# A change to a kernel

A Trainium2 kernel in raw Bass. Each change is traced through the code before it is run; then its result is given, and at the end why.

## The inputs

From the reference program:

~~~python
kernel_name = 'mk_recurrent_d2_jaxref_r8_12aa4e'
~~~

The reference program's inputs, by name, type and shape:

~~~text
L0_attn_x: float32 [1, 2048, 128]
L0_attn_Wq: float32 [128, 128]
L0_attn_bq: float32 [128]
L0_attn_Wk: float32 [128, 32]
L0_attn_bk: float32 [32]
L0_attn_Wv: float32 [128, 32]
L0_attn_bv: float32 [32]
L0_attn_ln_g: float32 [128]
L0_attn_ln_b: float32 [128]
L0_attn_Wo: float32 [128, 128]
L0_attn_bo: float32 [128]
L0_ffn_gate_W: float32 [128, 8]
L0_ffn_W1: float32 [8, 128, 64]
L0_ffn_b1: float32 [8, 64]
L0_ffn_W2: float32 [8, 64, 128]
L0_ffn_b2: float32 [8, 128]
L0_ffn_Ws1: float32 [128, 64]
L0_ffn_bs1: float32 [64]
L0_ffn_Ws2: float32 [64, 128]
L0_ffn_bs2: float32 [128]
L0_ffn_route_scale: float32 []
L1_attn_Wq: float32 [128, 128]
L1_attn_bq: float32 [128]
L1_attn_Wk: float32 [128, 128]
L1_attn_bk: float32 [128]
L1_attn_Wv: float32 [128, 128]
L1_attn_bv: float32 [128]
L1_attn_Wo: float32 [128, 128]
L1_attn_bo: float32 [128]
L1_ffn_router_w: float32 [64, 128]
L1_ffn_w_gate: float32 [64, 128, 96]
L1_ffn_w_up: float32 [64, 128, 96]
L1_ffn_w_down: float32 [64, 96, 128]
L1_ffn_ws_gate_up: float32 [128, 192]
L1_ffn_ws_down: float32 [96, 128]
~~~

## The kernel

This version passes the check below. Parts that the changes do not touch are left out, as marked.

~~~python
import numpy as np
import concourse.bass as bass
from concourse import mybir
from contextlib import ExitStack
FP32 = mybir.dt.float32
BF16 = mybir.dt.bfloat16
I32 = mybir.dt.int32
U32 = mybir.dt.uint32
ALU = mybir.AluOpType
ACT = mybir.ActivationFunctionType
AX = mybir.AxisListType
P = 128
T = 2048
D = 128
NT = T // P
CH = 512
NC = T // CH
TPC = CH // P
H = 16
HD = D // H
KV0 = 4
NG = 4
HPG = H // NG
VW = HD + 1
E0, F0 = 8, 64
E1, F1, TOPK, CAP = 64, 96, 8, 64
NJ = E1 // 2
JB = 4
ROUNDS = CAP // 8
EPT = P // 8
QPR = E1 // EPT
MP = NT // 2
UB = 4
NPW = 3
NU = H * NC * MP
V2 = VW * VW
LN_EPS = 1e-5
MASKED = -1e30
YAT_TOP = 1.1
YAT_A = 2.1 * 2.1
YAT_B = 2 * 2.1 - YAT_TOP
IN_SHAPES = {
# ... lines 43 to 50 left out
def two_layers(nc, ins, out, scratch, lin, slot_out):
    ctx = ExitStack()
    with ctx:
        def sb(name, shape, dt=FP32):
            return ctx.enter_context(nc.sbuf_tensor(name, shape, dt))
        def sem(name):
            return ctx.enter_context(nc.semaphore(name))
        bank = [ctx.enter_context(nc.psum_tensor(f"bank{i}", [P, CH], FP32)) for i in range(4)]
        pair_bank = [ctx.enter_context(nc.psum_tensor(f"pair_bank{i}", [P, 2, CH], FP32)) for i in range(2)]
        X = sb("X", [P, NT, D])
        XN = sb("XN", [P, NT, D])
        XNT = sb("XNT", [P, T])
        QFT = sb("QFT", [P, H // 2, T], BF16)
        KFT = sb("KFT", [P, H // 2, T], BF16)
        Q32 = sb("Q32", [P, NT, D])
        K32 = sb("K32", [P, NT, D])
        VA = sb("VA", [P, NT, H * VW + 32 - VW])
        WORK = sb("WORK", [P, 2, HPG * 2 * CH])
        SG = sb("SG", [P, NT, D])
        AO = Q32
# ... lines 71 to 84 left out
        OT = nrm[:, 0:2, :]
# ... lines 86 to 103 left out
        GC = sb("GC", [1, H * VW])
        work = WORK[:, :, :].rearrange("p a b -> p (a b)")
        workb = work.bitcast(BF16)
        QF = workb[:, 0:8192].rearrange("p (b t n) -> p b t n", b=2, t=TPC)
        KF = workb[:, 8192:16384].rearrange("p (b t n) -> p b t n", b=2, t=TPC)
        NM = E0 * F0 // P + 1
# ... lines 110 to 112 left out
        HT = lambda c, m: ht_slots[c % 2 * NM + m]
        MF = sb("MF", [P, TPC, 2, P], BF16)
        MX = sb("MX", [P, 2, HPG * TPC, NC])
# ... lines 116 to 119 left out
        xn = XN[:].rearrange("p t n -> p (t n)")
        split_rest = [XN[:, 0:2 * TPC, :], XNT[:, 0:2 * CH].rearrange("p (t n) -> p t n", n=D)]
        PW = work[:, 0:NPW * UB * CH].rearrange("p (b u n) -> p b u n", b=NPW, u=UB)
        NUM = work[:, NPW * UB * CH:].rearrange("p (t h n) -> p t h n", t=NT, h=H)
        DEN = nrm[:, 3, 0:NT * H].rearrange("p (t h) -> p t h", h=H)
        TS = nrm[0:V2, 0:2, :]
        a0, a1, a2 = np.cumsum([0, 2 * CH, 2 * TPC * V2]).tolist()
        UCOPY = XNT[:, a0:a1].rearrange("p (b n) -> p b n", b=2)
        TT = XNT[:, a1:a2].rearrange("p (b n) -> p b n", b=2)
        MM = xn[:, 0:2 * MP * V2].rearrange("p (b m n) -> p b m n", b=2, m=MP)
        MT = xn[:, 2 * MP * V2:3 * MP * V2].rearrange("p (m n) -> p m n", m=MP)
        LROW = iota[:, 0:H * V2].rearrange("p (h n) -> p h n", h=H)
        LG, RP, MK, EX = (work[:, T + i * NT * E1:T + (i + 1) * NT * E1].rearrange("p (t e) -> p t e", t=NT) for i in range(4))
        MX8 = sb("MX8", [P, NT, 8])
        SC = work[0:E1, NJ * (D + E1):NJ * (D + E1) + T]
        IOD = work[0:E1, 0:T]
        TK = sb("TK", [E1, CAP])
        TOK = sb("TOK", [P, NJ])
        IDX = sb("IDX", [P, NJ], I32)
        WS = sb("WS", [P, NJ])
        WT = sb("WT", [E1, CAP])
        AR = sb("AR", [E1, 2, EPT, 8])
# ... lines 142 to 146 left out
        CODE = early_qft[:, 0:NT * E1].rearrange("p (t e) -> p t e", e=E1)
        VALID = early_qft[:, NT * E1:2 * NT * E1].rearrange("p (t e) -> p t e", e=E1)
        MKB = early_qft[:, 2 * NT * E1:2 * NT * E1 + NT * E1 // 2].bitcast(BF16).rearrange("p (t e) -> p t e", e=E1)
        GPD = TOPK // 2
        GY = wgu0[:].rearrange("p (b k n) -> p b k n", b=3, k=GPD)
        WSEL = work[:, NJ * (D + E1):NJ * (D + E1) + ROUNDS * E1].rearrange("p (r q a) -> p r q a", r=ROUNDS, q=QPR)
        YW = XNT[:, 2 * CH:4 * CH].rearrange("p (b j n) -> p b j n", b=2, j=JB)
        SQ = work[:, NJ * (D + E1) + T // 2:NJ * (D + E1) + T // 2 + CH]
        GX = work[:, 0:NJ * (D + E1)].rearrange("p (j n) -> p j n", j=NJ)
        XBT = KFT[:, :, :].rearrange("p a b -> p (a b)").bitcast(FP32)[:, 0:NJ * P].rearrange("p (j n) -> p j n", j=NJ)
        HH = XN[:].rearrange("p t n -> p (t n)")[0:F1, :].rearrange("p (b n) -> p b n", b=4)
        SHH = SG[:].rearrange("p t n -> p (t n)")[0:F1, :]
        later_kft = KFT[:, :, :].rearrange("p a b -> p (a b)").bitcast(FP32)[:, NJ * P:2 * NJ * P]
        later_qft = QFT[:, :, :].rearrange("p a b -> p (a b)").bitcast(FP32)[:, H // 4 * T - 2 * 2 * JB * D:]
        NGU, NDN = 2 * 2 * JB * F1, 2 * JB * D
        wgu = [m.rearrange("p (w h j f) -> p w h j f", w=2, h=2, j=JB) for m in (
            wgu0[:], later_kft[:, 0:NGU], later_kft[:, NGU:2 * NGU])]
        wdn = [m[0:F1].rearrange("p (h j n) -> p h j n", h=2, j=JB) for m in (
            later_qft[:, 0:NDN], later_qft[:, NDN:2 * NDN], later_kft[:, 2 * NGU:2 * NGU + NDN])]
        def sems(*names):
            return {n: sem(n) for n in names}
        S = sems(
            "consts", "selectors", "dve_step", "pool_step", "out_stored",
            "moe_rows_out", "linear_out", "linear_in")
        weights_in = [sem(f"weights_in{c}") for c in range(3)]
        x_in = [sem(f"x_in{c}") for c in range(NC)]
        gu_in = [sem(f"gate_up_in{c}") for c in range(3)]
        dn_in = [sem(f"down_in{c}") for c in range(3)]
        y_stored = [sem(f"y_stored{c}") for c in range(2)]
        outputs_in = [sem(f"outputs_in{c}") for c in range(3)]
        gathered = [sem(f"gathered{c}") for c in range(ROUNDS)]
        L = [
# ... lines 179 to 184 left out
        F = sems("gates_psum", "sig_ready", "gates_ready", "gateT_psum", "gateT_ready", "h_psum", "h_act",
                 "gsel_psum", "h_gated", "ffn_silu")
        M = sems("max_scores", "max_done", "minus_max", "mT_psum", "m_rows_a", "m_rows_b")
        R = sems("logits_psum", "logits_evac", "shifted", "exp_ready", "route_ready", "maskT_psum", "score_ready",
# ... lines 189 to 191 left out
        Y = sems("distances", "copied", "product", "logs", "inverse", "sums", "sums_evac", "sumsT", "sumsT_evac",
# ... lines 193 to 200 left out
        NJB = NJ // JB
        WEIGHTS = [
# ... lines 203 to 216 left out
        STEPS = [(c, g) for c in range(NC) for g in range(NG)]
        def causal_units(c):
            full = [[(2 * m, 0, CH), (2 * m + 1, CH, CH)] for m in range(TPC * c // 2)]
            b = TPC * c
            return full + [[(b, 0, CH), (b + 1, CH, CH - P), (b + 3, 2 * CH - P, P)], [(b + 2, 0, CH - 2 * P)]]
        def yat_units(c):
            return [[(2 * m, 0, CH), (2 * m + 1, CH, CH)] for m in range(NT // 2)]
        UNITS = [causal_units, yat_units]
        KSTEPS = [[(n, k) for n, (c, g) in enumerate(STEPS) for k in range(len(UNITS[l](c)))] for l in range(2)]
        width_of = lambda unit: unit[-1][1] + unit[-1][2]
        N_KSTEPS = [len(k) for k in KSTEPS]
        def scores(l, ks):
            return HPG * ks
        MAXIMA = [[(hd, i, kc) for hd in range(HPG) for i in range(TPC) for kc in range(c + 1)] for c, g in STEPS]
        MAX_BASE = np.cumsum([0] + [len(m) for m in MAXIMA]).tolist()
        PIECES = (("logits", 0), ("logits", 1), ("values", 0), ("values", 1), ("logits", 2), ("values", 2),
                  ("logits", 3), ("values", 3))
        NPC = len(PIECES)
        KS_WIDTH = [width_of(UNITS[0](STEPS[n][0])[k]) for n, k in KSTEPS[0]]
        PIECE_WIDTH = [KS_WIDTH[ks] if what == "logits" else KS_WIDTH[max(ks - 1, 0)]
                       for ks in range(len(KSTEPS[0])) for what, _ in PIECES]
        FIRST_KS = [ks for ks, (n, k) in enumerate(KSTEPS[0]) if k == 0] + [len(KSTEPS[0])]
        def maxima_plan():
            plan, done, first = [], MAX_BASE[1], 0
            for n in range(len(STEPS) - 1):
                end = NPC * (FIRST_KS[n + 1] - 1) + 2
                total, at = sum(PIECE_WIDTH[first:end]), 0
                for piece in range(first, end):
                    at += PIECE_WIDTH[piece]
                    plan.append(MAX_BASE[n + 1] + len(MAXIMA[n + 1]) * at // total)
                first = end
            return plan + [MAX_BASE[-1]] * (NPC * len(KSTEPS[0]) - len(plan))
        MAX_PLAN = maxima_plan()
        MAX_OF = [(n, i) for n, m in enumerate(MAXIMA) for i in range(len(m))]
        SPLIT_AFTER = (3, 5)
        REFINE_AFTER, SCALE_AFTER, RANKS_AFTER, SHARED_AFTER, LINEAR_AFTER = 0, 1, 1, (4, 5), 6
        hidden_step = lambda c, m: NM * c + m + max(0, c - 1)
        down_step = lambda c: NM * min(c + 2, NC) + c
        H_STEPS = down_step(NC - 1) + 1
        ACT_KEYS = (1, 2)
# ... lines 257 to 272 left out
            def store_outputs(b):
                sp.wait_ge(R["y_weighted"], b + 1)
                for h in range(2):
                    sp.dma_start(slot_out_rows[:, h * NJ + b * JB:h * NJ + (b + 1) * JB, :],
                                 YW[h * CAP:(h + 1) * CAP, b % 2]).then_inc(y_stored[b % 2], 16)
# ... lines 278 to 303 left out
        def _(pool):
            n_pool = [0]
            def step(ins_):
                n_pool[0] += 1
                ins_.then_inc(S["pool_step"], 1)
                pool.wait_ge(S["pool_step"], n_pool[0])
# ... lines 310 to 422 left out
            def pair_matrices(h):
                if h >= 1:
                    pool.wait_ge(Y["matrices"], h)
                if h >= 2:
                    pool.wait_ge(Y["sums"], NC * MP * (h - 1))
                V3 = VA[:, :, h * VW:(h + 1) * VW].rearrange("p (m b) j -> p m b j", b=2)
                K3 = K32[:, :, h * HD:(h + 1) * HD].rearrange("p (m b) i -> p m b i", b=2)
# ... lines 430 to 435 left out
                step(last)
                pool.tensor_tensor(MM[:, h % 2], MM[:, h % 2], MT, ALU.add).then_inc(Y["matrices"], 1)
            def combine(i):
                h, c = divmod(i, NC)
# ... lines 440 to 450 left out
                pool.tensor_tensor(NUM[:, ts, h, :], t_[:, :, 0, 0:HD], t_[:, :, HD, 0:HD], ALU.add)
                pool.tensor_tensor(DEN[:, ts, h], t_[:, :, 0, HD], t_[:, :, HD, HD], ALU.add).then_inc(Y["combined"], 1)
            def gather_outputs(i):
                t, half = divmod(i, 2)
                for k in range(GPD):
                    pool.indirect_dma_start(
                        out=GY[:, i % 3, k, :], out_offset=None, in_=slot_out[:, :],
                        in_offset=bass.IndirectOffsetOnAxis(ap=slot_rows[:, t, half * GPD + k:half * GPD + k + 1].bitcast(U32), axis=0),
                    ).then_inc(outputs_in[i % 3], 16)
            def add_outputs(i):
                t = i // 2
                pool.wait_ge(outputs_in[i % 3], 16 * GPD * (i // 3 + 1))
                step(pool.tensor_tensor(GY[:, i % 3, 0:2], GY[:, i % 3, 0:2], GY[:, i % 3, 2:4], ALU.add))
                step(pool.tensor_tensor(GY[:, i % 3, 0], GY[:, i % 3, 0], GY[:, i % 3, 1], ALU.add))
                step(pool.tensor_tensor(SG[:, t, :], SG[:, t, :], GY[:, i % 3, 0], ALU.add))
# ... lines 466 to 483 left out
        def _(act):
            def norm(l):
                act.wait_ge(L[l]["var_ready"], 1)
                act.activation(nrm[:, 1, 0:NT], nrm[:, 0, 0:NT], ACT.Sqrt).then_inc(L[l]["std_ready"], 1)
                for c in range(NC):
                    act.wait_ge(L[l]["xnT_psum"], c + 1)
                    act.copy(XNT[:, c * CH:(c + 1) * CH], bank[c % 2][:]).then_inc(L[l]["xnT_ready"], 1)
            def evacuate_qkv(l, scale, nk, tiles, src_of):
                for t in tiles:
                    src = src_of(t)
                    act.wait_ge(L[l]["proj_psum"], t + 1)
                    act.activation(Q32[:, t, :], src[:, 0:D], ACT.Copy, scale=scale)
                    act.copy(K32[:, t, 0:nk * HD], src[:, D:D + nk * HD])
                    act.copy(VA[:, t, 0:nk * VW].rearrange("p (h n) -> p h n", n=VW)[:, :, 0:HD],
                             src[:, D + nk * HD:D + 2 * nk * HD].rearrange("p (h n) -> p h n", n=HD)).then_inc(L[l]["qkv_evac"], 1)
            def evacuate_features(l, c):
                for t in range(c * TPC, (c + 1) * TPC):
                    act.wait_ge(L[l]["featT_psum"], t + 1)
                    src = pair_bank[t % 2][:, 0, :].bitcast(BF16).rearrange("p (a n) -> p a n", n=P)
                    last = act.copy(QFT[:, :, t * P:(t + 1) * P], src)
                    if l == 1 and c in ACT_KEYS:
                        last = act.copy(KFT[:, :, t * P:(t + 1) * P],
                                        pair_bank[t % 2][:, 1, :].bitcast(BF16).rearrange("p (a n) -> p a n", n=P))
                    last.then_inc(L[l]["qfeat_evac"], 1)
            def duplicates(c):
                act.wait_ge(L[1]["staged"], c + 1)
                q = QF[:, c % 2].rearrange("p t (h n) -> p (t h) n", n=64)
                act.copy(q[:, :, 16:24], q[:, :, 8:16])
                act.copy(q[:, :, 32:40], q[:, :, 8:16]).then_inc(N1["dup_queries"], 1)
            norm(0)
            act.wait_ge(F["gates_psum"], 1)
# ... lines 515 to 518 left out
            for c in range(NC):
                act.wait_ge(F["gateT_psum"], c + 1)
                act.copy(gateT[0:E0, c * CH:(c + 1) * CH], bank[c % 2][0:E0, :]).then_inc(F["gateT_ready"], 1)
            def ffn_out(c):
                i = down_step(c)
                act.wait_ge(F["h_psum"], i + 1)
                act.copy(SG[:, c * TPC:(c + 1) * TPC, :], bank[i % 2][:].rearrange("p (t n) -> p t n", n=D)).then_inc(F["h_act"], 1)
            for c in range(NC + 1):
                for m in range(NM if c < NC else 0):
# ... lines 528 to 532 left out
                if c >= 1:
                    ffn_out(c - 1)
                    evacuate_features(0, c - 1)
            act.preload_act_table_set("natural_log_exp_and_others")
            def m_rows(n):
                c, g = STEPS[n]
                act.wait_ge(M["mT_psum"], n + 1)
                src = bank[3][:, :].bitcast(BF16).rearrange("p (a n) -> p a n", n=CH)
                act.copy(QFT[0:2, 2 * g:2 * g + 2, c * CH:(c + 1) * CH], src[0:2]).then_inc(M["m_rows_a"], 1)
            m_rows(0)
            for ks, (n, k) in enumerate(KSTEPS[0]):
                c, g = STEPS[n]
                w = width_of(UNITS[0](c)[k])
                for hd in range(HPG):
                    if hd == 3 and k == len(UNITS[0](c)) - 1 and n + 1 < len(STEPS):
                        m_rows(n + 1)
                    u = HPG * ks + hd
                    act.wait_ge(L[0]["scores"], u + 1)
                    if ks >= 2 and hd == 0:
                        act.wait_ge(L[0]["sums"], ks - 1)
                    act.activation(WORK[:, ks % 2, hd * 2 * CH:hd * 2 * CH + w],
                                   pair_bank[u % 2][:].rearrange("p a b -> p (a b)")[:, 0:w],
                                   ACT.Exp).then_inc(L[0]["probs"], 1)
            def end_layer(l):
                for c in range(NC):
                    act.wait_ge(L[l]["lnT_psum"], c + 1)
                    if l == 0:
                        act.activation(XNT[:, c * CH:(c + 1) * CH], bank[c % 2][:], ACT.Identity, bias=ln_b[:],
                                       scale=ln_g[:]).then_inc(L[l]["lnT_ready"], 1)
                    else:
                        act.copy(XNT[:, c * CH:(c + 1) * CH], bank[c % 2][:]).then_inc(L[l]["lnT_ready"], 1)
            act.wait_ge(L[0]["ao_ready"], len(STEPS) + 1)
            act.activation(nrm[:, 1, 0:NT], nrm[:, 0, 0:NT], ACT.Sqrt).then_inc(L[0]["std_ready"], 1)
            act.activation(SG[:], SG[:], ACT.Silu).then_inc(F["ffn_silu"], 1)
            end_layer(0)
            norm(1)
            for b in range(2):
                act.wait_ge(R["logits_psum"], b + 1)
                act.copy(LG[:, 8 * b:8 * b + 8, :], bank[b][:].rearrange("p (t e) -> p t e", e=E1)).then_inc(R["logits_evac"], 1)
            pair_side = lambda t: pair_bank[t % 2][:, 0, :]
            evacuate_qkv(1, 1.0, H, range(0, 8), pair_side)
# ... lines 574 to 576 left out
            def shared_silu(c):
                act.wait_ge(R["sh_psum"], c + 1)
                if c >= 2:
                    act.wait_ge(R["sh_ready"], c - 1)
                act.activation(HH[:, c % 2, :], pair_bank[c % 2][0:F1, 0, :], ACT.Silu).then_inc(R["sh_silu"], 1)
# ... lines 582 to 584 left out
            for b in range(NJB):
                act.wait_ge(R["xbT_psum"], b + 1)
                act.copy(XBT[:, b * JB:(b + 1) * JB, :].rearrange("p j n -> p (j n)"), bank[2 + b % 2][:]).then_inc(R["xbT_ready"], 1)
            shared_silu(2)
            shared_silu(3)
            act.wait_ge(N1["qk_sq"], 1)
            act.activation(nrm[:, 1, :], nrm[:, 0, :], ACT.Sqrt).then_inc(N1["qk_norm"], 1)
            for b in range(NJB):
# ... lines 593 to 598 left out
                if b >= 2:
                    act.wait_ge(R["y_psum"], b - 1)
                act.copy(HH[:, 2 + b % 2, :], pair_bank[b % 2][0:F1, 1, :]).then_inc(R["silu_ready"], 1)
                if b == SPLIT_AFTER[0] + 2:
                    duplicates(0)
                if b in SHARED_AFTER:
                    for c in range(2 * SHARED_AFTER.index(b), 2 * SHARED_AFTER.index(b) + 2):
                        act.wait_ge(R["shared_psum"], c + 1)
                        act.copy(SG[:, c * TPC:(c + 1) * TPC, :], bank[c % 2][:].rearrange("p (t n) -> p t n", n=D)).then_inc(R["shared_evac"], 1)
            duplicates(1)
            for c in range(NC):
# ... lines 610 to 613 left out
            def evacuate_pair_sums(i):
                act.wait_ge(Y["sums"], MP * (i + 1))
                if i >= 2:
                    act.wait_ge(Y["sumsT"], i - 1)
                act.copy(TS[:, i % 2, :], bank[i % 2][0:V2, :]).then_inc(Y["sums_evac"], 1)
            def evacuate_transposed(i):
                act.wait_ge(Y["sumsT"], i + 1)
                if i >= 2:
                    act.wait_ge(Y["combined"], i - 1)
                act.copy(TT[:, i % 2, :], bank[2 + i % 2][:, 0:TPC * V2]).then_inc(Y["sumsT_evac"], 1)
            NB = NU // UB
            BPI = MP // UB
# ... lines 626 to 643 left out
        def _(dve):
            n_dve = [0]
            def step(ins_):
                n_dve[0] += 1
                ins_.then_inc(S["dve_step"], 1)
                dve.wait_ge(S["dve_step"], n_dve[0])
            def inverse_std(l, ready_sem, ready_value, first):
                n = NT
                dve.wait_ge(ready_sem, ready_value)
                refine(n, 0.0)
            def refine(n, add):
                v, s, r, y = (nrm[:, i, 0:n] for i in range(4))
                step(dve.tensor_scalar(s, s, 1e-30, None, ALU.max))
                step(dve.reciprocal(r, s))
                step(dve.tensor_tensor(y, v, r, ALU.mult))
                step(dve.tensor_tensor(y, y, s, ALU.add))
                step(dve.tensor_scalar(y, y, 0.5, add, ALU.mult, ALU.add))
                step(dve.reciprocal(y, y))
            def stats(src, l, c):
                for t in range(c * TPC, (c + 1) * TPC):
                    last = dve.bn_stats(st[:, t, :], src[:, t, :])
                step(last)
                for t in range(c * TPC, (c + 1) * TPC):
                    last = dve.bn_aggr(mv[:, t, :], st[:, t, :])
                step(last)
            def layernorm(l, src, dst, var_sem, std_wait, done_sem):
                step(dve.tensor_scalar(nrm[:, 0, 0:NT], mv[:, :, 1], LN_EPS, None, ALU.add))
                dve.sem_inc(var_sem, 1)
                dve.wait_ge(L[l]["std_ready"], std_wait)
                refine(NT, 0.0)
                for t in range(NT):
                    last = dve.tensor_scalar(dst[:, t, :], src[:, t, :], mv[:, t, 0:1], nrm[:, 3, t:t + 1],
                                             ALU.subtract, ALU.mult)
                    if t % TPC == TPC - 1:
                        last.then_inc(done_sem, 1)
# ... lines 679 to 700 left out
            def evacuate_kfeatures(l, nk, c):
                for t in range(c * TPC, (c + 1) * TPC):
                    dve.wait_ge(L[l]["featT_psum"], t + 1)
                    src = pair_bank[t % 2][:, 1, :].bitcast(BF16)[:, 0:nk * 64].rearrange("p (a n) -> p a n", n=P)
                    if l == 0:
                        dve.tensor_copy(KFT[0:64, 0:nk:2, t * P:(t + 1) * P], src[0:64])
                        dve.tensor_copy(KFT[64:128, 1:nk:2, t * P:(t + 1) * P], src[64:128]).then_inc(L[l]["kfeat_evac"], 1)
                    else:
                        dve.tensor_copy(KFT[:, 0:nk // 2, t * P:(t + 1) * P], src).then_inc(L[l]["kfeat_evac"], 1)
# ... lines 710 to 728 left out
            dve.tensor_tensor(gatew[:], small[:, :, 16:24],
                              nrm[:, 1, 0:NT].unsqueeze(2).to_broadcast([P, NT, E0]), ALU.mult).then_inc(F["gates_ready"], 1)
            dve.wait_ge(L[0]["qkv_evac"], NT)
            for c in range(NC):
                for m in range(NM - 1):
                    i = (NM - 1) * c + m
                    dve.wait_ge(F["h_act"], hidden_step(c, m) + 1)
                    dve.wait_ge(F["gsel_psum"], i + 1)
                    dve.tensor_tensor(HT(c, m), HT(c, m), bank[2 + i % 2][:], ALU.mult).then_inc(F["h_gated"], 1)
                split_features(0, KV0, c)
                if c >= 1:
                    evacuate_kfeatures(0, KV0, c - 1)
            evacuate_kfeatures(0, KV0, NC - 1)
            def maxima(lo, hi):
                for u in range(lo, hi):
                    n, i = MAX_OF[u]
                    hd, qt, kc = MAXIMA[n][i]
                    c, g = STEPS[n]
                    w = CH if kc < c else (qt + 1) * P
                    dve.wait_ge(M["max_scores"], u + 1)
                    dve.reduce_max(MX[:, n % 2, hd * TPC + qt, kc:kc + 1], bank[u % 2][:, 0:w], AX.X).then_inc(M["max_done"], 1)
            def minus_max(n):
                c, g = STEPS[n]
                dve.wait_ge(M["max_done"], MAX_BASE[n + 1])
                m32 = small[:, 0, 0:16]
                m3 = m32.rearrange("p (a b) -> p a b", a=HPG)
                step(dve.tensor_reduce(m32, MX[:, n % 2, :, 0:c + 1], axis=AX.X, op=ALU.max))
                step(dve.tensor_scalar(m32, m32, -1.0, None, ALU.mult))
                if n >= 1:
                    dve.wait_ge(M["mT_psum"], n)
                hi = MF[:].rearrange("p t a (e n) -> p (a e) t n", n=64)
                step(dve.tensor_copy(hi[:, :, :, 0], m3))
                dve.tensor_tensor(hi[:, :, :, 1], m3, hi[:, :, :, 0], ALU.subtract).then_inc(M["minus_max"], 1)
            def max_rows(n):
                c, g = STEPS[n]
                dve.wait_ge(M["mT_psum"], n + 1)
                src = bank[3][:, :].bitcast(BF16).rearrange("p (a n) -> p a n", n=CH)
                dve.tensor_copy(QFT[64:66, 2 * g:2 * g + 2, c * CH:(c + 1) * CH], src[64:66]).then_inc(M["m_rows_b"], 1)
            def evacuate_sums(l, n):
                dve.wait_ge(L[l]["sums"], sum(1 for m, _ in KSTEPS[l] if m <= n))
                if n >= 2:
                    dve.wait_ge(L[l]["sumsT"], n - 1)
                dve.tensor_copy(OT[:, n % 2, :], bank[2][:]).then_inc(L[l]["sums_evac"], 1)
            def normalize(l, n):
                c, g = STEPS[n]
                dve.wait_ge(L[l]["sumsT"], n + 1)
                src = bank[3][:].rearrange("p (t h n) -> p t h n", t=TPC, n=32)
                den = small[:, 1, 0:16].rearrange("p (t h) -> p t h", t=TPC)
                if l == 0:
                    step(dve.reciprocal(den, src[:, :, :, HD]))
                else:
                    step(dve.tensor_scalar(den, src[:, :, :, HD], 1e-6, None, ALU.add))
                    step(dve.reciprocal(den, den))
                dst = AO[:, c * TPC:(c + 1) * TPC, g * 32:(g + 1) * 32].rearrange("p t (h n) -> p t h n", n=HD)
                dve.tensor_tensor(dst, src[:, :, :, 0:HD], den.unsqueeze(3).to_broadcast([P, TPC, HPG, HD]),
                                  ALU.mult).then_inc(L[l]["ao_ready"], 1)
            maxima(0, MAX_BASE[1])
            minus_max(0)
            max_rows(0)
            for n in range(len(STEPS) + 1):
                first = NPC * FIRST_KS[n]
                done = MAX_PLAN[first - 1] if n >= 1 else MAX_BASE[1]
                if n < len(STEPS):
                    maxima(done, MAX_PLAN[first + NPC - 2])
                if n >= 1:
                    evacuate_sums(0, n - 1)
                if n < len(STEPS):
                    maxima(MAX_PLAN[first + NPC - 2], MAX_PLAN[first + NPC])
                if n >= 1:
                    normalize(0, n - 1)
                if n == len(STEPS) - 1:
                    dve.wait_ge(L[0]["ao_ready"], n)
                    for c in range(NC - 1):
                        stats(AO, 0, c)
                if n + 1 < len(STEPS):
                    last = NPC * (FIRST_KS[n + 1] - 1)
                    maxima(MAX_PLAN[first + NPC], MAX_BASE[n + 2])
# ... lines 806 to 809 left out
            def add_branches(l):
                for c in range(NC):
                    ts = slice(c * TPC, (c + 1) * TPC)
                    dve.wait_ge(L[l]["y_psum"], c + 1)
                    dve.tensor_tensor(AO[:, ts, :], bank[2 + c % 2][:].rearrange("p (t n) -> p t n", n=D), SG[:, ts, :],
                                      ALU.mult).then_inc(L[l]["y_used"], 1)
                    dve.wait_ge(L[l]["y_used"], c + 1)
                    dve.tensor_tensor(X[:, ts, :], X[:, ts, :], AO[:, ts, :], ALU.add).then_inc(L[l]["x_done"], 1)
                    if l == 0:
                        dve.wait_ge(L[0]["x_done"], c + 1)
                        stats(X, 1, c)
            dve.wait_ge(L[0]["ao_ready"], len(STEPS))
            stats(AO, 0, NC - 1)
            layernorm(0, AO, AO, L[0]["ao_ready"], 2, L[0]["ao_ready"])
# ... lines 824 to 828 left out
            def squares():
                dve.wait_ge(L[1]["qkv_evac"], NT)
                for i, src in enumerate(flat):
                    for c in range(NC):
                        at = i * n1 + c * TPC * H
                        step(dve.tensor_tensor(SQ, src[:, c * CH:(c + 1) * CH], src[:, c * CH:(c + 1) * CH], ALU.mult))
                        step(dve.tensor_reduce(nrm[:, 0, at:at + TPC * H], SQ.rearrange("p (a n) -> p a n", n=HD), axis=AX.X, op=ALU.add))
                dve.sem_inc(N1["qk_sq"], 1)
            def scale_queries_keys():
                for i, (src, sign) in enumerate(zip(flat, (1.0, -1.0))):
                    s3 = src.rearrange("p (a n) -> p a n", n=HD)
                    dve.scalar_tensor_tensor(s3, s3, sign, nrm[:, 3, i * n1:(i + 1) * n1].unsqueeze(2).to_broadcast([P, n1, HD]),
                                             ALU.mult, ALU.mult).then_inc(N1["qk_scaled"], 1)
                dve.wait_ge(N1["qk_scaled"], 2)
            def find_slot_rows():
                for half in range(2):
                    ts = slice(half * NT // 2, (half + 1) * NT // 2)
                    rank = bank[half][:].rearrange("p (t e) -> p t e", e=E1)
                    dve.wait_ge(R["rank_psum"], half + 1)
                    dve.scalar_tensor_tensor(VALID[:, ts], rank, CAP + 0.5, MKB[:, ts], ALU.is_le, ALU.mult)
                    step(dve.tensor_tensor(CODE[:, ts], rank, expert_base[:].unsqueeze(1).to_broadcast([P, NT // 2, E1]), ALU.add))
                    step(dve.tensor_tensor(CODE[:, ts], CODE[:, ts], VALID[:, ts], ALU.mult))
                for t in range(NT):
                    last = dve.max(MX8[:, t, :], CODE[:, t, :])
                step(last)
                dve.tensor_copy(slot_rows[:], MX8[:]).then_inc(R["rows_ready"], 1)
# ... lines 855 to 860 left out
            step(last)
            dve.tensor_tensor(EX, LG, MX8[:, :, 0:1].to_broadcast([P, NT, E1]), ALU.subtract).then_inc(R["shifted"], 1)
            step(dve.tensor_tensor(MK, LG, RP, ALU.not_equal))
            dve.wait_ge(R["exp_ready"], 1)
            step(dve.tensor_tensor(EX, EX, MK, ALU.mult))
            step(dve.tensor_reduce(nrm[:, 0, 0:NT], EX, axis=AX.X, op=ALU.add))
            step(dve.reciprocal(nrm[:, 1, 0:NT], nrm[:, 0, 0:NT]))
            dve.tensor_tensor(EX, EX, nrm[:, 1, 0:NT].unsqueeze(2).to_broadcast([P, NT, E1]), ALU.mult).then_inc(R["route_ready"], 1)
            dve.wait_ge(S["selectors"], 1)
            step(dve.tensor_scalar(IOD, iota[0:E1, :], -1.0, float(T), ALU.mult, ALU.add))
# ... lines 871 to 875 left out
            def round_indices(r):
                dve.wait_ge(R["slotT_psum"], r + 1)
                cols = slice(r * QPR, (r + 1) * QPR)
                step(dve.tensor_scalar(TOK[:, cols], bank[r % 2][:, 0:QPR], -1.0, float(T), ALU.mult, ALU.add))
                dve.tensor_scalar(IDX[:, cols], TOK[:, cols], float(T - 1), None, ALU.min).then_inc(R["idx_ready"], 1)
            for r in range(ROUNDS):
                step(dve.max(TK[:, 8 * r:8 * r + 8], SC))
                dve.tensor_tensor(AR[:, r % 2], TK[:, 8 * r:8 * r + 8].unsqueeze(1).to_broadcast([E1, EPT, 8]), expert_row[:],
                                  ALU.mult).then_inc(R["slots_ready"], 1)
                if r < ROUNDS - 1:
                    step(dve.match_replace(SC, TK[:, 8 * r:8 * r + 8], SC, 0.0))
# ... lines 887 to 889 left out
            for c in range(NC):
# ... lines 891 to 893 left out
                dve.tensor_tensor(SHH[:, c * CH:(c + 1) * CH], pair_bank[c % 2][0:F1, 1, :],
                                  HH[:, c % 2, :], ALU.mult).then_inc(R["sh_ready"], 1)
            for r in range(ROUNDS):
                dve.wait_ge(gathered[r], 16 * QPR)
# ... lines 898 to 906 left out
            for b in range(NJB):
# ... lines 908 to 910 left out
                dve.tensor_tensor(YW[:, b % 2], bank[2 + b % 2][:].rearrange("p (j n) -> p j n", n=D),
                                  WS[:, b * JB:(b + 1) * JB].unsqueeze(2).to_broadcast([P, JB, D]), ALU.mult).then_inc(R["y_weighted"], 1)
                if b == REFINE_AFTER:
                    dve.wait_ge(N1["qk_norm"], 1)
# ... lines 915 to 922 left out
            dve.tensor_copy(G32[:], bank[0][:, 0:H * VW])
            dve.tensor_scalar(GC[:], bank[1][0:1, 0:H * VW], -YAT_B, None, ALU.mult).then_inc(N1["g_ready"], 1)
            for c in range(NC):
                if c not in ACT_KEYS:
                    evacuate_kfeatures(1, H, c)
                if c + 2 < NC:
                    split_features(1, H, c + 2)
            for u in range(NU):
                dve.wait_ge(Y["distances"], u + 1)
                if u % UB == 0 and u // UB >= NPW:
                    dve.wait_ge(Y["sums"], UB * (u // UB - NPW + 1))
                dve.tensor_copy(UCOPY[:, u % 2, :], pair_bank[u % 2][:, 1, :]).then_inc(Y["copied"], 1)
                dve.wait_ge(Y["copied"], u + 1)
                dve.tensor_tensor(PW[:, (u // UB) % NPW, u % UB, :], pair_bank[u % 2][:, 0, :], UCOPY[:, u % 2, :],
                                  ALU.mult).then_inc(Y["product"], 1)
            dve.wait_ge(Y["combined"], NU // MP)
            step(dve.tensor_scalar(DEN, DEN, 1e-6, None, ALU.add))
            step(dve.reciprocal(DEN, DEN))
            dve.tensor_tensor(AO[:].rearrange("p t (h n) -> p t h n", n=HD), NUM,
                              DEN.unsqueeze(3).to_broadcast([P, NT, H, HD]), ALU.mult).then_inc(L[1]["ao_ready"], 1)
            dve.wait_ge(R["z_silu"], 1)
            add_branches(1)
        @block.tensor
        def _(pe):
            def transpose_tiles(src, c, dst):
                for i in range(TPC):
                    last = pe.transpose(dst[:, i * P:(i + 1) * P], src[:, c * TPC + i, :], ident[:])
                return last
            def norm(l):
                for c in range(NC):
                    pe.wait_ge(L[l]["xn_ready"], c + 1)
                    if c >= 2:
                        pe.wait_ge(L[l]["xnT_ready"], c - 1)
                    transpose_tiles(XN, c, bank[c % 2]).then_inc(L[l]["xnT_psum"], 1)
            def project(l, w, b, n):
                pe.wait_ge(L[l]["xnT_ready"], NC)
                for t in range(NT):
                    if t >= 2:
                        pe.wait_ge(L[l]["qkv_evac"], t - 1)
                    o = bank[t % 2] if l == 0 else pair_bank[t % 2][:, 0, :]
                    pe.matmul(o[:, 0:n], XNT[:, t * P:(t + 1) * P], w[:], start=True, stop=False)
                    pe.matmul(o[:, 0:n], first_row[:], b[:], start=False, stop=True).then_inc(L[l]["proj_psum"], 1)
            def features(l, nk, chunk):
                for t in range(chunk * TPC, (chunk + 1) * TPC):
# ... lines 967 to 998 left out
            def hidden(c):
                for m in range(NM):
# ... lines 1001 to 1004 left out
                    w = w1[:, m * P:(m + 1) * P] if m < NM - 1 else ws1[:]
                    pe.matmul(bank[i % 2][0:rows, :], w, XNT[:, c * CH:(c + 1) * CH], start=True, stop=True).then_inc(F["h_psum"], 1)
                    if m < NM - 1:
                        j = (NM - 1) * c + m
                        if j >= 2:
                            pe.wait_ge(F["h_gated"], j - 1)
                        pe.matmul(bank[2 + j % 2][:], gsel[:, m, :], gateT[:, c * CH:(c + 1) * CH], start=True, stop=True).then_inc(F["gsel_psum"], 1)
            def down(c):
                pe.wait_ge(F["h_gated"], (NM - 1) * (c + 1))
# ... lines 1014 to 1057 left out
            def unit_sums(ks, quarter):
# ... lines 1059 to 1062 left out
                if quarter == 0:
                    pe.wait_ge(L[0]["probs"], HPG * (ks + 1))
                    if k == 0 and n >= 1:
                        pe.wait_ge(L[0]["sums_evac"], n)
                last_quarter = 3 if len(unit) > 1 else 1
                for blk, at, w in blocks:
# ... lines 1069 to 1074 left out
                if quarter == last_quarter:
                    last.then_inc(L[0]["sums"], 1)
            def sums_transpose(l, n):
                pe.wait_ge(L[l]["sums_evac"], n + 1)
                if n >= 1:
                    pe.wait_ge(L[l]["ao_ready"], n)
                if l == 0:
                    k = min(n + 2, len(STEPS))
                    pe.wait_ge(M["m_rows_a"], k)
                    pe.wait_ge(M["m_rows_b"], k)
                for i in range(TPC):
                    last = pe.transpose(bank[3][:, i * P:(i + 1) * P], OT[:, n % 2, i * P:(i + 1) * P], ident[:])
                last.then_inc(L[l]["sumsT"], 1)
            def max_scores(lo, hi):
                for u in range(lo, hi):
# ... lines 1090 to 1101 left out
            def max_transpose(n):
                pe.wait_ge(M["minus_max"], n + 1)
                if n >= 2:
                    pe.wait_ge(L[0]["ao_ready"], n - 1)
                dst = bank[3][:].bitcast(BF16).rearrange("p (a n) -> p a n", n=CH)
                for a in range(2):
                    for i in range(TPC):
                        last = pe.transpose(dst[:, a, i * P:(i + 1) * P], MF[:, i, a, :], identb[:])
                last.then_inc(M["mT_psum"], 1)
# ... lines 1111 to 1128 left out
                        max_transpose(n + 1)
            for quarter in range(2):
                unit_sums(len(KSTEPS[0]) - 1, quarter)
            sums_transpose(0, nsteps - 1)
            def end_layer(l, w, b):
                for c in range(NC):
                    if l == 0:
                        pe.wait_ge(L[0]["ao_ready"], nsteps + 1 + c + 1)
                    else:
                        pe.wait_ge(L[1]["ao_ready"], 1)
                    if c >= 2:
                        pe.wait_ge(L[l]["lnT_ready"], c - 1)
                    transpose_tiles(AO, c, bank[c % 2]).then_inc(L[l]["lnT_psum"], 1)
                for t in range(NT):
                    c, i = divmod(t, TPC)
                    if i == 0:
                        pe.wait_ge(L[l]["lnT_ready"], c + 1)
                        if c >= 2:
                            pe.wait_ge(L[l]["y_used"], c - 1)
                    o = bank[2 + c % 2][:, i * D:(i + 1) * D]
                    pe.matmul(o, XNT[:, t * P:(t + 1) * P], w[:], start=True, stop=False)
                    last = pe.matmul(o, first_row[:], b[:], start=False, stop=True)
                    if i == TPC - 1:
                        last.then_inc(L[l]["y_psum"], 1)
            pe.wait_ge(weights_in[2], 16 * len(WEIGHTS[2]))
            end_layer(0, wo[0], bo[0])
            norm(1)
            pe.wait_ge(L[1]["xnT_ready"], NC)
            for t in range(NT):
                last = pe.matmul(bank[t // 8][:, (t % 8) * E1:(t % 8 + 1) * E1], XNT[:, t * P:(t + 1) * P], router[:], start=True, stop=True)
# ... lines 1159 to 1169 left out
            def shared(c):
                if c < 2:
                    pe.wait_ge(L[1]["qkv_evac"], NT)
                else:
                    pe.wait_ge(R["sh_ready"], c - 1)
                for which in range(2):
                    last = pe.matmul(pair_bank[c % 2][0:F1, which, :], wsgu[:, which * F1:(which + 1) * F1],
                                     XNT[:, c * CH:(c + 1) * CH], start=True, stop=True)
                last.then_inc(R["sh_psum"], 1)
# ... lines 1179 to 1181 left out
            for r in range(ROUNDS + 2):
                if r < ROUNDS:
# ... lines 1184 to 1187 left out
                    pe.matmul(bank[r % 2][:, 0:QPR], AR[:, r % 2].rearrange("p a s -> p (a s)"), expert_tile[:],
                              start=True, stop=True).then_inc(R["slotT_psum"], 1)
                b = r - 2
                if b >= 0:
# ... lines 1192 to 1208 left out
            def ranks():
                pe.wait_ge(R["ws_ready"], 1)
                pe.wait_ge(R["mask_copied"], 1)
                for half in range(2):
                    first, end = half * NT // 2, (half + 1) * NT // 2
                    pe.matmul(bank[half][:], upto[:], MKB[:, first:end].rearrange("p t e -> p (t e)"), start=True, stop=False)
                    for t in range(end - 1):
                        at = max(t + 1, first)
                        last = pe.matmul(bank[half][:, (at - first) * E1:], all_ones[:],
                                         MKB[:, t:t + 1].to_broadcast([P, end - at, E1]), start=False, stop=t == end - 2)
                    last.then_inc(R["rank_psum"], 1)
            def shared_out(c):
                pe.wait_ge(R["rows_ready"], 1)
                if c >= 2:
                    pe.wait_ge(R["shared_evac"], c - 1)
                for i in range(TPC):
                    t = c * TPC + i
                    last = pe.matmul(bank[c % 2][:, i * D:(i + 1) * D], SHH[:, t * P:(t + 1) * P], wsd[:], start=True, stop=True)
                last.then_inc(R["shared_psum"], 1)
            def linear_part():
                pe.wait_ge(N1["qk_scaled"], 2)
                pe.wait_ge(R["shared_evac"], NC)
                for t in range(NT):
                    pe.matmul(bank[0][:, 0:H * VW], K32[:, t, :], VA[:, t, 0:H * VW], start=t == 0, stop=t == NT - 1)
                for t in range(NT):
                    last = pe.matmul(bank[1][0:1, 0:H * VW], ones_col[:], VA[:, t, 0:H * VW], start=t == 0, stop=t == NT - 1)
                last.then_inc(N1["g_psum"], 1)
            xbt5 = XBT.rearrange("p (r q) (a s) -> p r q a s", r=ROUNDS, a=EPT)
            expert_rows = lambda e: xbt5[:, :, e // EPT, e % EPT, :]
            def gate_up(b):
                pe.wait_ge(R["xbT_ready"], NJB)
                pe.wait_ge(gu_in[b % len(wgu)], 64 * (b // len(wgu) + 1))
                if b >= 2:
                    pe.wait_ge(R["silu_ready"], b - 1)
                for which in range(2):
                    for i in range(JB):
                        for half in range(2):
                            last = pe.matmul(pair_bank[b % 2][0:F1, which, i * P + half * CAP:i * P + (half + 1) * CAP],
                                             wgu[b % len(wgu)][:, which, half, i, :],
                                             expert_rows(half * NJ + b * JB + i), start=True, stop=True)
                last.then_inc(R["gu_psum"], 1)
            def expert_down(b):
                pe.wait_ge(R["h_ready"], b + 1)
                pe.wait_ge(dn_in[b % len(wdn)], 32 * (b // len(wdn) + 1))
                if b >= 2:
                    pe.wait_ge(R["y_weighted"], b - 1)
                for i in range(JB):
                    for half in range(2):
                        last = pe.matmul(bank[2 + b % 2][64 * half:64 * half + 64, i * D:(i + 1) * D],
                                         HH[:, 2 + b % 2, i * P + half * CAP:i * P + (half + 1) * CAP],
                                         wdn[b % len(wdn)][:, half, i, :], start=True, stop=True)
                last.then_inc(R["y_psum"], 1)
# ... lines 1261 to 1277 left out
            def distances(u):
                i, m = divmod(u, MP)
                h, c = divmod(i, NC)
                r = 64 * (h % 2)
                if u >= 2:
                    pe.wait_ge(Y["product"], u - 1)
                for b in range(2):
                    blk = 2 * m + b
                    last = pe.matmul(pair_bank[u % 2][:, b, :], KFT[r:r + 64, h // 2, blk * P:(blk + 1) * P],
                                     QFT[r:r + 64, h // 2, c * CH:(c + 1) * CH], start=True, stop=True)
                last.then_inc(Y["distances"], 1)
            def pair_sums(u):
                i, m = divmod(u, MP)
                h, c = divmod(i, NC)
                if u % UB == 0:
                    pe.wait_ge(Y["inverse"], u // UB + 1)
                if m == 0:
                    pe.wait_ge(Y["matrices"], h + 1)
                    if i >= 2:
                        pe.wait_ge(Y["sums_evac"], i - 1)
                last = pe.matmul(bank[i % 2][0:V2, :], MM[:, h % 2, m, :], PW[:, (u // UB) % NPW, u % UB, :],
                                 start=m == 0, stop=m == MP - 1)
                last.then_inc(Y["sums"], 1)
            def pair_sums_transpose(i):
                pe.wait_ge(Y["sums_evac"], i + 1)
                if i >= 2:
                    pe.wait_ge(Y["sumsT_evac"], i - 1)
                for q in range(TPC):
                    last = pe.transpose(bank[2 + i % 2][:, q * V2:(q + 1) * V2], TS[:, i % 2, q * P:(q + 1) * P], ident[0:V2, 0:V2])
                last.then_inc(Y["sumsT"], 1)
            LAG = 2 * UB
# ... lines 1309 to 1317 left out
def kernel(**inputs):
# ... lines 1319 to 1345 left out
    for name, shape in IN_SHAPES.items():
        arrays[f"in_{name}"] = np.ascontiguousarray(laid[name])
        assert arrays[f"in_{name}"].shape == shape, name
        ins[name] = nc.dram_tensor(f"in_{name}", shape, FP32, kind="ExternalInput").ap()
    out = nc.dram_tensor("out", (T, D), FP32, kind="ExternalOutput").ap()
    scratch = nc.dram_tensor("token_rows", (T, D + E1), FP32, kind="Internal").ap()
    lin = nc.dram_tensor("linear_part", (H, V2), FP32, kind="Internal").ap()
    slot_out = nc.dram_tensor("slot_outputs", (1 + E1 * CAP, D), FP32, kind="Internal").ap()
# ... lines 1354 to 1357 left out
~~~

## The check

Each version is built for the chip and then run in the instruction-level simulator with its race detector on. The run must end, and the outputs must be finite and agree with the reference within bounds. A version can fail by a data race, a semaphore race, a deadlock, NaN or inf, wrong values, a read of memory that it has not written, or a refusal by the build. The simulator fills memory that was never written with NaN and refuses most reads of bytes that still belong to an earlier tile.

## Change 1, to the kernel above

~~~diff
--- before.py
+++ after.py
@@ -539,6 +539,11 @@
                 act.wait_ge(M["mT_psum"], n + 1)
                 src = bank[3][:, :].bitcast(BF16).rearrange("p (a n) -> p a n", n=CH)
                 act.copy(QFT[0:2, 2 * g:2 * g + 2, c * CH:(c + 1) * CH], src[0:2]).then_inc(M["m_rows_a"], 1)
+            def evacuate_sums(n):
+                act.wait_ge(L[0]["sums"], FIRST_KS[n + 1])
+                if n >= 2:
+                    act.wait_ge(L[0]["sumsT"], n - 1)
+                act.copy(OT[:, n % 2, :], bank[2][:]).then_inc(L[0]["sums_evac"], 1)
             m_rows(0)
             for ks, (n, k) in enumerate(KSTEPS[0]):
                 c, g = STEPS[n]
@@ -553,6 +558,9 @@
                     act.activation(WORK[:, ks % 2, hd * 2 * CH:hd * 2 * CH + w],
                                    pair_bank[u % 2][:].rearrange("p a b -> p (a b)")[:, 0:w],
                                    ACT.Exp).then_inc(L[0]["probs"], 1)
+                if k == 0 and n >= 1:
+                    evacuate_sums(n - 1)
+            evacuate_sums(len(STEPS) - 1)
             def end_layer(l):
                 for c in range(NC):
                     act.wait_ge(L[l]["lnT_psum"], c + 1)
@@ -764,11 +772,6 @@
                 dve.wait_ge(M["mT_psum"], n + 1)
                 src = bank[3][:, :].bitcast(BF16).rearrange("p (a n) -> p a n", n=CH)
                 dve.tensor_copy(QFT[64:66, 2 * g:2 * g + 2, c * CH:(c + 1) * CH], src[64:66]).then_inc(M["m_rows_b"], 1)
-            def evacuate_sums(l, n):
-                dve.wait_ge(L[l]["sums"], sum(1 for m, _ in KSTEPS[l] if m <= n))
-                if n >= 2:
-                    dve.wait_ge(L[l]["sumsT"], n - 1)
-                dve.tensor_copy(OT[:, n % 2, :], bank[2][:]).then_inc(L[l]["sums_evac"], 1)
             def normalize(l, n):
                 c, g = STEPS[n]
                 dve.wait_ge(L[l]["sumsT"], n + 1)
@@ -789,11 +792,7 @@
                 first = NPC * FIRST_KS[n]
                 done = MAX_PLAN[first - 1] if n >= 1 else MAX_BASE[1]
                 if n < len(STEPS):
-                    maxima(done, MAX_PLAN[first + NPC - 2])
-                if n >= 1:
-                    evacuate_sums(0, n - 1)
-                if n < len(STEPS):
-                    maxima(MAX_PLAN[first + NPC - 2], MAX_PLAN[first + NPC])
+                    maxima(done, MAX_PLAN[first + NPC])
                 if n >= 1:
                     normalize(0, n - 1)
                 if n == len(STEPS) - 1:
@@ -935,11 +934,13 @@
                 dve.wait_ge(Y["copied"], u + 1)
                 dve.tensor_tensor(PW[:, (u // UB) % NPW, u % UB, :], pair_bank[u % 2][:, 0, :], UCOPY[:, u % 2, :],
                                   ALU.mult).then_inc(Y["product"], 1)
-            dve.wait_ge(Y["combined"], NU // MP)
-            step(dve.tensor_scalar(DEN, DEN, 1e-6, None, ALU.add))
-            step(dve.reciprocal(DEN, DEN))
-            dve.tensor_tensor(AO[:].rearrange("p t (h n) -> p t h n", n=HD), NUM,
-                              DEN.unsqueeze(3).to_broadcast([P, NT, H, HD]), ALU.mult).then_inc(L[1]["ao_ready"], 1)
+            for c in range(NC):
+                ts = slice(c * TPC, (c + 1) * TPC)
+                dve.wait_ge(Y["combined"], NU // MP - NC + c + 1)
+                step(dve.tensor_scalar(DEN[:, ts], DEN[:, ts], 1e-6, None, ALU.add))
+                step(dve.reciprocal(DEN[:, ts], DEN[:, ts]))
+                dve.tensor_tensor(AO[:, ts, :].rearrange("p t (h n) -> p t h n", n=HD), NUM[:, ts],
+                                  DEN[:, ts].unsqueeze(3).to_broadcast([P, TPC, H, HD]), ALU.mult).then_inc(L[1]["ao_ready"], 1)
             dve.wait_ge(R["z_silu"], 1)
             add_branches(1)
         @block.tensor
@@ -1135,7 +1136,7 @@
                     if l == 0:
                         pe.wait_ge(L[0]["ao_ready"], nsteps + 1 + c + 1)
                     else:
-                        pe.wait_ge(L[1]["ao_ready"], 1)
+                        pe.wait_ge(L[1]["ao_ready"], c + 1)
                     if c >= 2:
                         pe.wait_ge(L[l]["lnT_ready"], c - 1)
                     transpose_tiles(AO, c, bank[c % 2]).then_inc(L[l]["lnT_psum"], 1)
~~~

### Trace

1. Hunks in order.
   - ACT gains `evacuate_sums(n)`: waits `L[0]["sums"]` and `sumsT`, copies `bank[2]` to `OT[:, n % 2, :]`, increments `sums_evac`.
   - The ACT step loop calls it after the four exponentials when `k == 0 and n >= 1`, and once after the loop.
   - DVE loses its `evacuate_sums`.
   - The DVE loop merges two `maxima` ranges into one and drops the call.
   - DVE's layer-1 finish is cut into `NC` = 4 chunks over `DEN`, `NUM` and `AO`, with `combined` thresholds and one `ao_ready` increment each.
   - PE `end_layer(1)` waits `ao_ready` at `c + 1` instead of 1.

2. Are the new counts on ACT the old ones? The old wait was `sum(1 for m, _ in KSTEPS[l] if m <= n)`. `FIRST_KS` holds the index of each step's first unit plus the total, so `FIRST_KS[n + 1]` is the same number. For c = 0 there are 2 units, so n = 0 gives 2 both ways. The last, `FIRST_KS[16]`, is the total number of units. The appended entry covers it.

3. Is the copy legal, and who owns its bytes? ACT may read PSUM and write SBUF. `OT = nrm[:, 0:2, :]` has 512-wide rows, as the removed DVE copy shows. Slot n % 2 was last read by the PE transpose of n - 2. ACT waits `sumsT >= n - 1`, which counts transposes 0 to n - 2, and this closes that reuse. Earlier DVE reads of `nrm[:, 1, 0:NT]` end before `gates_ready`, long before the first attention sum. Afterwards `layernorm(0, ...)` on DVE writes `nrm[:, 0]` behind `normalize`, whose `dve.wait_ge(L[l]["sumsT"], n + 1)` follows both ACT's write and PE's read.

4. Can PE overwrite `bank[2]` too early? `unit_sums` has `pe.wait_ge(L[0]["sums_evac"], n)` at `k == 0`, and only ACT now raises that semaphore for layer 0 in the printed lines. For n = 1 it needs 1, which is `evacuate_sums(0)`. The bank is therefore read out before the next group begins.

5. Can ACT and PE deadlock? For n = 1, `FIRST_KS[1]` = 2. ACT runs the four exponentials of ks 2 and then waits `sums >= 2`. In `PIECES`, ks 2's turn holds the values of ks 1. That unit has one block, so `last_quarter` is 1, reached at piece 3. It needs only `probs >= 8`, which ACT already supplied. The values of ks 2, which need `sums_evac >= 1`, come in ks 3's turn.
   The position of `sums_transpose` is in unprinted lines. The old DVE code took maxima through `first + NPC - 2` (the fourth logits piece) before evacuating, which points to a position after ACT's new place, without proving it.
   `m_rows(n + 1)` comes at the last k, which is at least 1, so it lies after the evacuation. The tail call waits for the final `unit_sums`, whose probabilities are all issued. No cycle shows.

6. Does DVE need the dropped wait? `normalize` still waits `sumsT`, and PE reaches that increment only through `sums_evac`. `maxima` touches `bank[0]`, `bank[1]` and `MX` only. The merged range has the same two ends. Nothing printed loses its order here.

7. The `combined` thresholds. `NU` = 16 * 4 * 8 = 512 and `NU // MP` = 64, so the waits are 61, 62, 63, 64. `combine(i)` has `h, c = divmod(i, NC)`, and i = 60 + c is the last head of chunk c. Waiting for 61 + c covers every head of that chunk. `DEN[:, ts]` occupies elements 64c to 64c + 63, and `NUM[:, ts]` elements 512c to 512c + 511. Pool's remaining combines write later chunks, which are disjoint. `AO` is `Q32`, and the printed consumers of layer-1 queries are past. The chunk arithmetic holds.

8. What did waiting for all 64 combines protect further down? PE's early transposes go to `bank[0]` and `bank[1]`. PE's own `pair_sums_transpose(62)` and `(63)` waited `sums_evac` 63 and 64, which frees those banks. `bank[2]` and `bank[3]` are written after `lnT_ready`, raised by ACT. ACT's `evacuate_transposed` calls must stand before `end_layer(1)`, since otherwise the passing version could never have reached `combined` 64. The banks close.

9. What about the destination of ACT's `end_layer(1)` copies, `XNT[:, c * CH:(c + 1) * CH]`? The views are `UCOPY = XNT[:, a0:a1]` and `TT = XNT[:, a1:a2]`, with `a1` = 2 * 512 = 1024 and `a2` = 1024 + 2 * 4 * 81 = 1672. `TT[:, 0]` is columns 1024 to 1347, and `TT[:, 1]` is 1348 to 1671. Chunks 0 and 1 write 0 to 1023, over `UCOPY`, whose last DVE reads precede the finish on the same queue. Chunk 2 writes 1024 to 1535 and chunk 3 writes 1536 to 2047, so both cover parts of `TT[:, 1]`.

10. Who may still use `TT[:, 1]`? ACT fills it for i = 63 in `evacuate_transposed(63)`, because 63 % 2 = 1. Pool consumes it in `combine(63)`. The definition of `t_` is partly left out, but `act.wait_ge(Y["combined"], i - 1)` before refilling `TT[:, i % 2]` marks `combine` as its consumer, and no other consumer is printed.
    - For chunk 2, ACT waits `lnT_psum >= 3`.
    - PE raises it after `ao_ready >= 3`.
    - DVE raises that after `combined >= 63`.
    - The 63rd increment is the end of `combine(62)`.

    `combine(63)` ends at 64 and is not in this chain. PE's other wait, `lnT_ready >= 1`, adds nothing about Pool. In the old code `ao_ready` followed `combined` 64, so the same ACT write was ordered.

11. Could another edge supply it? Chunk 3 is safe, since its chain holds `combined >= 64`. For chunk 2, only lines that are not printed, such as ACT lines 626 to 643, could hold an extra wait on 64. `end_layer` itself has none. The overview in the Trainium skill says engines run in parallel and synchronize only through semaphores, so Pool's reads of columns 1348 to 1535 and ACT's write of them have no order on the printed lines. The race is possible on timing and definite in the ordering graph.

12. Weighing. The move of the sums evacuation closes on `sums`, `sumsT` and `sums_evac`. The chunked finish is right for `DEN`, `NUM` and `AO`, but lets ACT's third `XNT` chunk overwrite part of `TT[:, 1]` before `combine(63)` is known to be finished. A race detector should report that before any value comparison. The remaining doubt is the unprinted lines, ACT's and `combine`'s above all. The forecast is a data race.

Verdict before the run: it fails with a data race (chance of passing: 12 in 100).

### Result

The version failed with a data race.

~~~text
RaceCondition: Single-core race (core 0)
WRITE(XNT) without proper synchronization with prior op READ(XNT) which is Pool instruction #901, but this WRITE is only synchronized with Pool instructions through #898.
Prior Instruction I-2093 :  PL TensorTensor wait:S[pool_step]>=459 out=[dt.float32@XNT_set+1348:[[2048, 128], [81, 4], [1, 36]]] in=[dt.float32@XNT_set+1348:[[2048, 128], [81, 4], [1, 36]], dt.float32@XNT_set+1384:[[2048, 128], [81, 4], [1, 36]]] op=AluOpType.add  update:S[pool_step]++1
Current Instruction I-4183 : ACT TensorCopy wait:S[l1_lnT_psum]>=3 out=[dt.float32@XNT_set+1024:[[2048, 128], [1, 512]]] in=[dt.float32@bank0_set:[[512, 128], [1, 512]]]  update:S[l1_lnT_ready]++1
~~~

## Trying a fix

Steps 10 and 11 found it: Pool #901 is the in-place add of `combine(63)` on `TT[:, 1]` from column 1348; ACT's I-4183, chunk 2, writes columns 1024 to 1535 knowing Pool only through #898. ACT alone needs `combined` at 64, leaving DVE's chunks intact.

~~~diff
--- before.py
+++ after.py
@@ -569,4 +569,6 @@
                                        scale=ln_g[:]).then_inc(L[l]["lnT_ready"], 1)
                     else:
+                        if c == 2:
+                            act.wait_ge(Y["combined"], NU // MP)
                         act.copy(XNT[:, c * CH:(c + 1) * CH], bank[c % 2][:]).then_inc(L[l]["lnT_ready"], 1)
             act.wait_ge(L[0]["ao_ready"], len(STEPS) + 1)
~~~

The new wait for 64 puts all of `combine(63)` before the copy of chunk 2, and chunk 3 follows on the same queue. Chunks 0 and 1 stay outside `TT`. The 64th increment needs nothing from `end_layer(1)`, provided that the last transposed evacuation stands before it, so no cycle appears. The remaining risk is a second race in the chunked finish, hidden so far behind the first. A pass is likely. Chance of passing: 90 in 100.

The patched version passed the check.

The run confirms that the wait for `combined` at 64 orders the race away without a deadlock; the patched version was not run on a chip. It cures the fault. Chunk 2's copy gives up its overlap with the last combine, while chunks 0 and 1 keep theirs and the chunked finish stays. The proviso about the last transposed evacuation, like the naming of #901 as part of `combine(63)`, rests on left-out lines.

## Why change 1 failed

The deciding rule comes from the overview in the Trainium skill: engines synchronize only through semaphores, and unsynced access to the same memory is a real hazard. Before the change, DVE waited for all 64 combines ahead of its one `ao_ready` increment, and that ordered every later `XNT` copy after Pool's last use of `TT`. A chip could get wrong sums if Pool is late (not run).

The trace in hindsight. Steps 9 and 10 decided it, and they hold. The first result settles step 11's doubt about the unprinted ACT lines: no wait there orders the Pool add before this copy. It also confirms that the left-out combine code works on `TT`. Step 5's position of `sums_transpose` rested on left-out lines and an inference from the old DVE order; the patched version leaves the moved evacuation unchanged and passes, so no deadlock occurred. Step 8's placing of `evacuate_transposed` was inferred from the passing version, soundly.

To carry over. When one wait for all of a producer's work is cut into per-chunk waits, list every later read or write that the old wait also ordered, including scratch views aliased to the destination such as `TT` inside `XNT`, and check each chunk's columns against what the producer steps not yet waited for still read or write.
